# A change to a kernel

A Trainium2 kernel in raw Bass. Each change is traced through the code before it is run; then its result is given, and at the end why.

## The inputs

From the reference program:

~~~python
kernel_name = 'mk_conv_attn_hybrid_d2_conv_nchw384_r2_262ab9'
~~~

The reference program's inputs, by name, type and shape:

~~~text
x: float32 [32, 192, 32, 32]
L0_conv_w_qkv: float32 [576, 192]
L0_conv_b_qkv: float32 [576]
L0_conv_temperature: float32 [8, 1, 1]
L0_conv_w_proj: float32 [192, 192]
L0_conv_b_proj: float32 [192]
L1_attn_Wq: float32 [192, 192]
L1_attn_Wk: float32 [192, 192]
L1_attn_Wv: float32 [192, 192]
L1_ffn_W1: float32 [768, 192]
L1_ffn_b1: float32 [768]
L1_ffn_W2: float32 [192, 768]
L1_ffn_b2: float32 [192]
~~~

## The kernel

This version passes the check below. Parts that the changes do not touch are left out, as marked.

~~~python
from contextlib import ExitStack
import numpy as np
import concourse.bass as bass
from concourse import mybir
F32 = mybir.dt.float32
F16 = mybir.dt.float16
BF16 = mybir.dt.bfloat16
ALU = mybir.AluOpType
ACT = mybir.ActivationFunctionType
AX = mybir.AxisListType
RMAX = bass.bass_isa.ReduceOp.max
RADD = bass.bass_isa.ReduceOp.add
P = 128
C = 192
CH = C // 2
NTOK = 1024
TT = NTOK // P
XH = 8
XD = C // XH
NH = 6
D = C // NH
HID = 4 * C
MH = HID // P
NGROUPS = 5
LN_EPS = 1e-5
Q_EPS = 1e-5
QB = 128.0
NORM_EPS2 = 1e-24
MASKED = -1e30
WTOP = 16.0
UNITS = NH * TT
TRIPLES = UNITS // 3
CHUNKS = [(n, c0, min(4, (n % 24) // 3 + 1 - c0)) for n in range(UNITS) for c0 in range(0, (n % 24) // 3 + 1, 4)]
PT_PER = len(CHUNKS) // 2
LAST_SLOT = 3 * (TRIPLES - 1) + 7
STEPS = ["xt0", "xt1", "xt2", "xt3", "g0", "g1", "wg0", "wg1", "na", "u", "mt", "t0", "t1", "t2", "t3",
         "z0", "z1", "z2", "z3", "qk0", "qk1", "qk2", "qk3", "qk4", "qk5", "v0", "v1", "v2", "v3"]
FREES = {"wg0": 2, "wg1": 2, "mt": 2}
FRONT_STEPS = len(STEPS)
FRONT_FREES = sum(FREES.get(s, 1) for s in STEPS)
def freed(step):
    return sum(FREES.get(s, 1) for s in STEPS[:STEPS.index(step) + 1])
SLOTS = {"xt0": 0, "xt1": 1, "xt2": 2, "xt3": 3, "g0a": 4, "g0": 5, "g1a": 6, "g1": 7, "wg0": 9, "wg1": 10,
         "na": 12, "u": 18, "mt": 20, "t0": 22, "t1": 23, "t2": 24, "t3": 25, "z0": 32, "z1": 33, "z2": 34,
         "z3": 35, "qk0": 36, "qk1": 37, "qk2": 38, "qk3": 39, "qk4": 40, "qk5": 41, "v0": 42, "v1": 43,
         "v2": 44, "v3": 45}
SMALL_SLOTS = {"norms": 13, "logits": 14, "xexp": 15, "attn": 16, "ln_stats": 26, "ln_norm": 29, "ln_lo": 30}
def hybrid_kernel(nc, x, wa, wb, wv, wpt, bp, temp, w3, w1, b1, w2, b2, out):
    B = x.shape[0]
    GS = B // NGROUPS
    assert GS % 2 == 0 and B - NGROUPS * GS == 2
    ctx = ExitStack()
    with ctx:
        def sb(name, shape, dt=F32):
            return ctx.enter_context(nc.sbuf_tensor(name, shape, dt))
        def sem(name):
            return ctx.enter_context(nc.semaphore(name))
        ident = sb("ident", [P, P])
        ident16 = sb("ident16", [P, P], F16)
# ... lines 60 to 64 left out
        WT = sb("WT", [CH + 1, 2, 2 * C])
        WV = sb("WV", [CH, 2, C + 1])
        WPT = sb("WPT", [CH, 2, C])
        IADD = sb("IADD", [CH + 1, 2, C])
# ... lines 69 to 75 left out
        B2 = sb("B2", [P, 2, C])
        sc = sb("sc", [P, 64])
        X = sb("X", [CH + 1, 2, NTOK])
        XT = sb("XT", [P, TT, C + 1])
        Z = XT[:, :, 0:C]
        zt = sb("zt", [P, 3, NTOK], F16)
        small = zt[:, :, :].rearrange("p a b -> p (a b)").bitcast(F32)
        G = small[0:CH + 1, 0:2 * (C + 1)].rearrange("p (a b) -> p a b", a=2)
        TK = small[0:CH + 1, 386:386 + 2 * C].rearrange("p (a b) -> p a b", a=2)
        U = small[0:CH, 770:770 + 2 * C].rearrange("p (a b) -> p a b", a=2)
        LOG = small[0:CH, 1154:1154 + 2 * CH].rearrange("p (a b) -> p a b", a=2)
        ATT = sb("ATT", [CH, 2, CH])
        NK = sb("NK", [CH, C + 2])
        MT = sb("MT", [CH + 1, 2, C])
        hi_z = sb("hi_z", [P, 3 * NTOK], F16)
        QKH = hi_z[:, :].rearrange("p (a b) -> p a b", a=3)
        zcat = hi_z[:, :].rearrange("p (a b) -> p a b", a=TT)
        PROD = hi_z[0:CH + 1, :].bitcast(F32)[:, 0:4 * C].rearrange("p (a b) -> p a b", a=2)
        T0 = sb("T0", [P, 2, TT, C])
        QS0 = sb("QS0", [P, NH, NTOK], F16)
        KS0 = sb("KS0", [P, NH, NTOK], F16)
        V0 = sb("V0", [P, TT, C])
        odd = sb("odd", [P, GS * 3 * NTOK if GS * 3 * NTOK > 18432 else 18432], F16)
        QS1 = odd[:, 0:6144].rearrange("p (a b) -> p a b", a=NH)
        KS1 = odd[:, 6144:12288].rearrange("p (a b) -> p a b", a=NH)
        QKL = odd[:, 12288:15360].rearrange("p (a b) -> p a b", a=3)
        V1 = odd[:, 15360:18432].bitcast(F32).rearrange("p (a b) -> p a b", a=TT)
        QS, KS, V = [QS0, QS1], [KS0, KS1], [V0, V1]
# ... lines 104 to 108 left out
        PS = work[:, 0:2048].rearrange("p (a b) -> p a b", a=2)
        PTS = work[:, 2048:6144].rearrange("p (a b) -> p a b", a=4)
        H = work[:, :].rearrange("p (h m n) -> p h m n", h=2, m=MH)
        JUNK = work[:, 0:2048].rearrange("p (a b) -> p a b", a=4)
        OS = work[0:CH, 0:2048].rearrange("p (h c n) -> p h c n", h=2, c=2)
        OT = work[:, 2048:2048 + 2 * 4 * C].rearrange("p (h n) -> p h n", h=2)
# ... lines 115 to 122 left out
        scratch = T1[:, :, :, :].rearrange("p a b c -> p (a b c)")
        W3f = sb("W3f", [P, 3, 3 * C]) if GS < 6 else scratch[:, 0:1728].rearrange("p (a b) -> p a b", a=3)
        W1f = sb("W1f", [P, 3, HID]) if GS < 6 else scratch[:, 1728:4032].rearrange("p (a b) -> p a b", a=3)
        W1c = sb("W1c", [P, 3, HID]) if GS < 6 else scratch[:, 4032:6336].rearrange("p (a b) -> p a b", a=3)
        W2f = sb("W2f", [P, MH, C]) if GS < 6 else scratch[:, 6336:7488].rearrange("p (a b) -> p a b", a=MH)
        W2c = sb("W2c", [P, MH, C]) if GS < 6 else scratch[:, 7488:8640].rearrange("p (a b) -> p a b", a=MH)
        amax, wscale, vback = sc[:, 0:3], sc[:, 3:6], sc[:, 6:7]
        qkback, qkprod = sc[:, 7:8], sc[:, 8:9]
        sum1, sum2 = sc[:, 10:15], sc[:, 15:20]
        run1, run2, gam1, gam2 = sc[:, 20:21], sc[:, 21:22], sc[:, 22:23], sc[:, 23:24]
        ge, gr, r1, c1 = sc[:, 24:25], sc[:, 25:26], sc[:, 26:27], sc[:, 27:28]
        ge2, gr2, r2, c2, c2n = sc[:, 28:29], sc[:, 29:30], sc[:, 30:31], sc[:, 31:32], sc[:, 32:33]
        clip_hi, clip_lo, rb1 = sc[:, 33:39], sc[:, 39:45], sc[:, 45:51]
        rqt = sc[0:CH, 51:53]
        xmax, xsum = sc[0:CH, 53:55], sc[0:CH, 55:57]
        rsum3 = sc[:, 57:60]
        xrec = sc[0:CH, 60:62]
        half = sc[:, 62:63]
        S = ctx.enter_context(nc.psum_tensor("S", [P, 2, 1024], F32))
        PT = [ctx.enter_context(nc.psum_tensor(f"PT{i}", [P, 512], F32)) for i in range(2)]
        OUT = ctx.enter_context(nc.psum_tensor("OUT", [P, 512], F32))
        FR = ctx.enter_context(nc.psum_tensor("FR", [P, 512], F32))
        Y = [S[:, i // 2, 512 * (i % 2):512 * (i % 2) + 512] for i in range(4)]
        ZP = [FR, OUT]
# ... lines 147 to 152 left out
        x_in = sem("x_in")
        front_full = sem("front_full")
        front_free = sem("front_free")
        norm2_made = sem("norm2_made")
        rnorm_made = sem("rnorm_made")
        xsoft = sem("xsoft")
        xexp_made = sem("xexp_made")
        ln_step = sem("ln_step")
        rstd_made = sem("rstd_made")
        zlo_made = sem("zlo_made")
        qkhi_made = sem("qkhi_made")
        qklo_made = sem("qklo_made")
        stacked = sem("stacked")
        scores_full = sem("scores_full")
        max_made = sem("max_made")
        exp_made = sem("exp_made")
        probs_read = sem("probs_read")
        pt_full = [sem(f"pt_full{i}") for i in range(2)]
        pt_free = [sem(f"pt_free{i}") for i in range(2)]
        pv_made = sem("pv_made")
        oT_made = sem("oT_made")
        o_back = sem("o_back")
        t1_step = sem("t1_step")
        ln2_step = sem("ln2_step")
        rstd2_made = sem("rstd2_made")
# ... lines 178 to 198 left out
        def groups(e, body, tail):
            with e.Fori(0, NGROUPS) as g:
                with e.Fori(0, GS // 2) as p:
                    body(e.snap(g * (GS // 2) + p), p)
                tail(g)
        LAST = NGROUPS * GS // 2
        def after(pair, u, per, n):
            return pair * (2 * per) + (u * per + n)
        def front_of(slot, run, parts):
            for name, at in parts:
                if at == slot:
                    run(name)
        def alone(e):
            e.sem_inc(passed, 1)
        block = ctx.enter_context(nc.Block())
        @block.sync
        def _(sp):
            for dst, src in ((WT[0:CH + 1, 0, :], wa), (WT[0:CH, 1, :], wb), (WV[:, :, :], wv), (WPT[:, :, :], wpt),
                             (tempc[:, :], temp), (W3f[:, :, :], w3), (W1f[:, :, :], w1), (B1[:, :], b1),
                             (W2f[:, :, :], w2), (B2[:, :, :], b2)):
                sp.dma_start(dst, src).then_inc(w_in, 16)
            sp.wait_ge(cst_made, 11)
            sp.dma_start(IADD[CH:CH + 1, 0, :], bp).then_inc(bias_in, 16)
            def load_x(b):
                sp.dma_start(X[0:CH, :, :], x[b].rearrange("(c p) n -> p c n", p=CH)).then_inc(x_in, 16)
            def front(pair, u, more):
                if more:
                    sp.wait_ge(front_full, after(pair, u, FRONT_STEPS, STEPS.index("t3") + 1))
                    load_x(pair * 2 + (u + 1))
                for m in range(3):
                    sp.wait_ge(qklo_made, after(pair, u, 6, 2 * m + 2))
                    for r in range(4):
                        i = 4 * m + r
                        stack = (QS if i < NH else KS)[u % 2]
                        srcs = (QKH, QKL, QKH, QKL) if i < NH else (QKH, QKH, QKL, QKL)
                        for part in range(4):
                            sp.dma_start(stack[32 * part:32 * part + 32, i % NH, :],
                                         srcs[part][32 * r:32 * r + 32, m, :]).then_inc(stacked, 16)
            def store(b, hf, n):
                sp.wait_ge(os_made, n)
                sp.dma_start(out[b].rearrange("(c p) n -> p c n", p=CH)[:, :, 512 * hf:512 * hf + 512],
                             OS[:, hf, :, :]).then_inc(stored, 16)
            sp.sem_inc(stored, 16)
            load_x(0)
            front(0, 0, True)
            def pair_body(pair, p):
                for u in range(2):
                    front(pair, u + 1, True)
            def group_tail(g):
                with sp.Fori(0, GS) as b:
                    for hf in range(2):
                        store(g * GS + b, hf, g * (2 * GS) + b * 2 + (hf + 1))
            groups(sp, pair_body, group_tail)
            front(LAST, 1, False)
            for u in range(2):
                for hf in range(2):
                    store(2 * LAST + u, hf, 4 * LAST + 2 * u + hf + 1)
            sp.wait_ge(stored, 16 * (2 * B + 1))
        @block.gpsimd
        def _(pool):
# ... lines 259 to 280 left out
            pool.wait_ge(prep, 3)
            pool.partition_all_reduce(amax, sc[:, 33:36], P, RMAX).then_inc(prep_all, 1)
            pool.wait_ge(prep, 3 + 2 * NGROUPS)
            pool.partition_all_reduce(sc[:, 10:20], sc[:, 36:46], P, RADD).then_inc(prep_all, 1)
            pool.wait_ge(prep, 3 + 2 * NGROUPS + 3)
            pool.tensor_tensor(qkback, qkprod, half, ALU.pow).then_inc(prep_all, 1)
            def front(pair, u):
                pool.wait_ge(norm2_made, after(pair, u, 1, 1))
                pool.tensor_tensor(NK[:, :], NK[:, :], halfneg[0:CH, :], ALU.pow).then_inc(rnorm_made, 1)
                pool.wait_ge(ln_step, after(pair, u, 25, 16))
                pool.tensor_tensor(rstd[:, :], mv[:, :, 1], epst[:, :], ALU.add).then_inc(rstd_made, 1)
                pool.wait_ge(rstd_made, after(pair, u, 2, 1))
                pool.tensor_tensor(rstd[:, :], rstd[:, :], halfneg[:, 0:TT], ALU.pow).then_inc(rstd_made, 1)
                pool.wait_ge(ln_step, after(pair, u, 25, 25))
                pool.tensor_tensor(zcat[:, :, C:2 * C], Z, zcat[:, :, 0:C], ALU.subtract).then_inc(zlo_made, 1)
            front(0, 0)
            def pair_body(pair, p):
                for u in range(2):
                    front(pair, u + 1)
            def group_tail(g):
                with pool.Fori(0, GS) as b:
                    ab = pool.snap(g * GS + b)
                    pool.wait_ge(ln2_step, ab * 25 + 16)
                    pool.tensor_tensor(rstd[:, :], mv[:, :, 1], epst[:, :], ALU.add).then_inc(rstd2_made, 1)
                    pool.wait_ge(rstd2_made, ab * 2 + 1)
                    pool.tensor_tensor(rstd[:, :], rstd[:, :], halfneg[:, 0:TT], ALU.pow).then_inc(rstd2_made, 1)
                    pool.wait_ge(ln2_step, ab * 25 + 25)
                    pool.tensor_tensor(zcat[:, :, C:2 * C], Z, zcat[:, :, 0:C], ALU.subtract).then_inc(z2lo_made, 1)
                pool.wait_ge(max1_step, (g + 1) * (GS * 14 + 1))
                alone(pool)
                pool.partition_all_reduce(gam1, run1, P, RMAX).then_inc(gam1_made, 1)
                pool.wait_ge(max2_step, (g + 1) * (GS * 2 + 1))
                alone(pool)
                pool.partition_all_reduce(gam2, run2, P, RMAX).then_inc(gam2_made, 1)
# ... lines 315 to 317 left out
        def _(pe):
# ... lines 319 to 323 left out
            def front_part(name, pair, u):
# ... lines 325 to 363 left out
                elif name == "u":
                    pe.wait_ge(xsoft, after(pair, u, 8, 8))
                    for j in range(2):
                        last = mm(FR[0:CH, C * j:C * j + C], ATT[:, j, :], WPT[:, j, :], start=True, stop=True)
                elif name == "mt":
                    for c, c0, m in ((0, 0, CH + 1), (1, CH + 1, CH)):
                        for j in range(2):
# ... lines 371 to 378 left out
                elif name[0] == "z":
# ... lines 380 to 382 left out
                    last = turn_z(FR, k)
                elif name.startswith("qk"):
                    i = int(name[2:])
                    m, hf = i // 2, i % 2
                    for j in range(3):
                        for w in (W3h, W3l):
                            last = mm(FR[:, :], w[:, j, P * m:P * m + P], zt[:, j, 512 * hf:512 * hf + 512],
                                      start=(j == 0 and w is W3h), stop=(j == 2 and w is W3l))
                else:
                    k = int(name[1:])
                    for t in range(2):
                        for j in range(3):
                            for w in (W3h, W3l):
                                last = mm(FR[:, C * t:C * t + C], zt[:, j, (2 * k + t) * P:(2 * k + t + 1) * P],
                                          w[:, j, 2 * C:3 * C], start=(j == 0 and w is W3h),
                                          stop=(j == 2 and w is W3l))
                last.then_inc(front_full, 1)
            def turn_z(bank, k):
                v = bank[:, :].bitcast(F16).rearrange("p (j n) -> p j n", j=4)
                for t in range(2):
                    for j in range(3):
                        last = tr(v[:, j, P * t:P * t + P], zcat[:, 2 * k + t, P * j:P * j + P], ident16[:, :])
                return last
            pe.sem_inc(ot_full, 1)
            for name in SLOTS:
                front_part(name, 0, 0)
            def attention(pair, u, with_front):
                f = u % 2
                pe.wait_ge(stacked, after(pair, u, 48 * 16, 48 * 16))
                pe.wait_ge(front_free, after(pair, u, FRONT_FREES, FRONT_FREES))
                for n in range(LAST_SLOT + 1):
                    if n < UNITS:
                        h, qt = 3 * (n // 24) + n % 3, (n % 24) // 3
                        if n >= 2:
                            pe.wait_ge(exp_made, after(pair, u, UNITS, n - 1))
                        q = QS[f][:, h, P * qt:P * qt + P]
                        w = P * (qt + 1)
                        for c0 in range(0, w, 512):
                            c1_ = min(w, c0 + 512)
                            diag = c1_ == w
                            last = mm(S[:, n % 2, c0:c1_], q, KS[f][:, h, c0:c1_], start=True, stop=not diag)
                        last = mm(S[:, n % 2, w - P:w], identb[:, :], causal[:, :], start=False, stop=True)
                        last.then_inc(scores_full, 1)
                    m = n - 2
                    if 0 <= m < UNITS:
                        pe.wait_ge(exp_made, after(pair, u, UNITS, m + 1))
                        mine = [(i, c) for i, c in enumerate(CHUNKS) if c[0] == m]
                        for i, (_, c0, k) in mine:
                            if i >= 2:
                                pe.wait_ge(pt_free[i % 2], after(pair, u, PT_PER, i // 2))
                            for j in range(k):
                                last = tr(PT[i % 2][:, P * j:P * j + P], PS[:, m % 2, P * (c0 + j):P * (c0 + j) + P],
                                          ident[:, :])
                            last.then_inc(pt_full[i % 2], 1)
                        pe.wait_ge(pt_full[mine[-1][0] % 2], after(pair, u, PT_PER, mine[-1][0] // 2 + 1))
                        pe.sem_inc(probs_read, 1)
                    if n % 3 == 2 and n >= 5 and (n - 5) // 3 < TRIPLES:
                        k = (n - 5) // 3
                        done = [i for i, c in enumerate(CHUNKS) if c[0] <= 3 * k + 2]
                        for b in range(2):
                            pe.wait_ge(pt_free[b], after(pair, u, PT_PER, sum(i % 2 == b for i in done)))
                        if k >= 1:
                            pe.wait_ge(t1_step, after(pair, u, 3 * TRIPLES, 3 * (k - 1) + 2))
                        qt = (3 * k % 24) // 3
                        for j in range(qt + 1):
                            for hh in range(3):
                                h = 3 * (k // 8) + hh
                                last = mm(OUT[32 * hh:32 * hh + 32, 0:P],
                                          V[f][:, j, D * h:D * h + D], PTS[:, (3 * k + hh) % 4, P * j:P * j + P],
                                          start=(j == 0), stop=(j == qt), tile_position=(0, 32 * hh))
                        last.then_inc(pv_made, 1)
                    if n % 3 == 1 and n >= 7 and (n - 7) // 3 < TRIPLES:
                        k = (n - 7) // 3
                        pe.wait_ge(oT_made, after(pair, u, TRIPLES, k + 1))
                        tr(OUT[:, 256:256 + CH], oT[:, k % 2, :], ident[0:CH, 0:CH]).then_inc(o_back, 1)
                    if with_front:
                        front_of(n, lambda name: front_part(name, pair, u + 1), SLOTS.items())
            def ffn1(rhs, bank, i):
                for j in range(3):
                    last = mm(bank, W1b[:, j, P * (i % 6):P * (i % 6) + P], rhs[:, j, :],
                              start=(j == 0), stop=(j == 2))
                return last
            def turn_out(src, hf):
                for c in range(2):
                    for t in range(4):
                        o = 512 * c + P * t
                        last = tr(S[0:CH, hf, o:o + P], src(t, c), ident[:, :])
                return last
            def pair_body(pair, p):
                for u in range(2):
                    attention(pair, u, True)
            def group_tail(g):
                nb = g + 1
                pe.wait_ge(t1_step, nb * (GS * 3 * TRIPLES))
                pe.wait_ge(front_free, nb * (GS * FRONT_FREES) + FRONT_FREES)
                pe.wait_ge(stacked, nb * (GS * 48 * 16) + 48 * 16)
                alone(pe)
                with pe.Fori(0, GS) as b:
                    ab = pe.snap(g * GS + b)
                    pe.wait_ge(z2lo_made, ab + 1)
                    for k in range(4):
                        if k >= 2:
                            pe.wait_ge(z2t_made, ab * 4 + (k - 1))
                        turn_z(ZP[k % 2], k).then_inc(z2t_full, 1)
                    for i in range(12):
                        if i % 6 == 0:
                            pe.wait_ge(z2t_made, ab * 4 + (2 + 2 * (i // 6)))
                        if i >= 4:
                            pe.wait_ge(abs_made, ab * 12 + (i - 3))
                        ffn1(Z2[:, b, i // 6], Y[i % 4], i).then_inc(y1_full, 1)
                pe.wait_ge(abs_made, nb * (GS * 12))
                alone(pe)
                with pe.Fori(0, GS) as b:
                    ab = pe.snap(g * GS + b)
                    for i in range(12):
                        if i >= 4:
                            pe.wait_ge(clip_made, ab * 12 + (i - 3))
                        ffn1(Z2[:, b, i // 6], Y[i % 4], i).then_inc(y_full, 1)
                    for tp in range(4):
                        hf = tp // 2
                        pe.wait_ge(gelu_made, ab * 12 + 6 * (hf + 1))
                        if tp >= 2:
                            pe.wait_ge(y2_made, ab * 4 + (tp - 1))
                        for t in range(2):
                            o = P * (2 * (tp % 2) + t)
                            for m in range(MH):
                                last = mm(PT[tp % 2][:, C * t:C * t + C], H[:, hf, m, o:o + P], W2b[:, m, :],
                                          start=(m == 0), stop=(m == MH - 1))
                        last.then_inc(y2_full, 1)
                with pe.Fori(0, GS) as b:
                    ab = pe.snap(g * GS + b)
                    for hf in range(2):
                        pe.wait_ge(o_step, ab * 4 + (2 * hf + 2))
                        if hf == 1:
                            pe.wait_ge(os_made, ab * 2 + 1)
                        turn_out(lambda t, c: OT[:, hf, C * t + CH * c:C * t + CH * c + CH], hf).then_inc(ot_full, 1)
                pe.wait_ge(os_made, nb * (2 * GS))
            groups(pe, pair_body, group_tail)
            attention(LAST, 0, True)
# ... lines 522 to 529 left out
        def _(act):
            A = nc.scalar.activation
            act.wait_ge(w_ready, 1)
            def front_part(name, pair, u):
                f = u % 2
                if name in ("g0a", "g1a", "na"):
                    return
                if name == "xexp":
                    act.wait_ge(xsoft, after(pair, u, 8, 5))
                    for j in range(2):
                        A(ATT[:, j, :], LOG[:, j, :], ACT.Exp, bias=xmax[:, j:j + 1],
                          accum_out=xsum[:, j:j + 1]).then_inc(xexp_made, 1)
                    return
                if name not in STEPS or name == "mt":
                    return
                act.wait_ge(front_full, after(pair, u, FRONT_STEPS, STEPS.index(name) + 1))
                if name.startswith("xt"):
                    k = int(name[2:])
                    o = A(XT[:, 2 * k:2 * k + 2, :], FR[:, 0:2 * (C + 1)].rearrange("p (t c) -> p t c", t=2), ACT.Copy)
                elif name in ("g0", "g1"):
                    c, m = int(name[1]), CH + 1 - int(name[1])
                    o = A(G[0:m, c, :], FR[0:m, 0:C + 1], ACT.Copy)
                elif name in ("wg0", "wg1"):
                    c, m = int(name[2]), CH + 1 - int(name[2])
                    act.wait_ge(front_free, after(pair, u, FRONT_FREES, freed(name) - 1))
                    o = A(TK[0:m, c, :], FR[0:m, C:2 * C], ACT.Copy)
                elif name == "u":
                    o = A(U[:, :, :], FR[0:CH, 0:2 * C].rearrange("p (a b) -> p a b", a=2), ACT.Copy)
                elif name[0] == "t":
                    k = int(name[1:])
                    o = A(T0[:, f, 2 * k:2 * k + 2, :], FR[:, 0:2 * C].rearrange("p (a b) -> p a b", a=2), ACT.Copy)
                elif name[0] == "z":
                    k = int(name[1:])
                    v = FR[:, :].bitcast(F16).rearrange("p (j n) -> p j n", j=4)
                    o = A(zt[:, :, 256 * k:256 * k + 256], v[:, 0:3, :], ACT.Copy)
                elif name.startswith("qk"):
                    i = int(name[2:])
                    A(QKH[:, i // 2, 512 * (i % 2):512 * (i % 2) + 512], FR[:, :], ACT.Copy,
                      scale=qkback).then_inc(qkhi_made, 1)
                    return
                else:
                    k = int(name[1:])
                    o = A(V[f][:, 2 * k:2 * k + 2, :], FR[:, 0:2 * C].rearrange("p (a b) -> p a b", a=2), ACT.Copy,
                          scale=vback)
                o.then_inc(front_free, 1)
# ... lines 575 to 578 left out
            def attention(pair, u, with_front):
                for n in range(LAST_SLOT + 1):
                    if n < UNITS:
                        act.wait_ge(max_made, after(pair, u, UNITS, n + 1))
                        if n >= 2:
                            act.wait_ge(probs_read, after(pair, u, UNITS, n - 1))
                        w = P * ((n % 24) // 3 + 1)
                        A(PS[:, n % 2, 0:w], S[:, n % 2, 0:w], ACT.Exp, bias=nmax[:, n:n + 1],
                          accum_out=rowsum[:, n:n + 1]).then_inc(exp_made, 1)
                    m = n - 2
                    for i, (m_, c0, k) in enumerate(CHUNKS):
                        if m_ == m and i % 4 == 3:
                            pt_copy(act, A, pair, u, i)
                    if n % 3 == 0 and n >= 6 and (n - 6) // 3 < TRIPLES:
                        k = (n - 6) // 3
                        act.wait_ge(pv_made, after(pair, u, TRIPLES, k + 1))
                        if k >= 2:
                            act.wait_ge(o_back, after(pair, u, TRIPLES, k - 1))
                        A(oT[:, k % 2, :], OUT[0:CH, 0:P], ACT.Copy).then_inc(oT_made, 1)
                    if with_front:
                        front_of(n, lambda name: front_part(name, pair, u + 1), order)
            def pt_copy(eng, copy, pair, u, i):
                m, c0, k = CHUNKS[i]
                eng.wait_ge(pt_full[i % 2], after(pair, u, PT_PER, i // 2 + 1))
                if m >= 4:
                    eng.wait_ge(pv_made, after(pair, u, TRIPLES, (m - 4) // 3 + 1))
                copy(PTS[:, m % 4, P * c0:P * (c0 + k)], PT[i % 2][:, 0:P * k], ACT.Copy).then_inc(pt_free[i % 2], 1)
            def put_out(hf, full):
                act.wait_ge(ot_full, full)
                A(OS[:, hf, :, :], S[0:CH, hf, :].rearrange("p (c n) -> p c n", c=2), ACT.Copy).then_inc(os_made, 1)
            def pair_body(pair, p):
                for u in range(2):
                    attention(pair, u, True)
            def group_tail(g):
                with act.Fori(0, GS) as b:
                    ab = act.snap(g * GS + b)
                    for i in range(12):
                        act.wait_ge(y1_full, ab * 12 + (i + 1))
                        if i >= 4:
                            act.wait_ge(max1_step, ab * 14 + g + (i - 3 + 1))
                        A(JUNK[:, i % 4, :], Y[i % 4], ACT.Abs, bias=B1[:, i % 6:i % 6 + 1]).then_inc(abs_made, 1)
                act.wait_ge(quant1_step, (g + 1) * 7)
                with act.Fori(0, GS) as b:
                    ab = act.snap(g * GS + b)
                    for i in range(12):
                        act.wait_ge(clip_made, ab * 12 + (i + 1))
                        h = H[:, i // 6, i % 6, :]
                        A(h, h, ACT.Gelu, bias=rb1[:, i % 6:i % 6 + 1], scale=r1).then_inc(gelu_made, 1)
                with act.Fori(0, GS) as b:
                    ab = act.snap(g * GS + b)
                    for hf in range(2):
                        if hf == 0:
                            act.wait_ge(stored, ab * 32 + 16)
                        put_out(hf, ab * 2 + (hf + 2))
                act.wait_ge(stored, (g + 1) * (GS * 32) + 16)
            groups(act, pair_body, group_tail)
            attention(LAST, 0, True)
            attention(LAST, 1, False)
            for u in range(2):
                act.wait_ge(stored, 16 * (4 * LAST + 2 * u + 1))
                for hf in range(2):
                    put_out(hf, 4 * LAST + 2 * u + hf + 2)
        @block.vector
        def _(dve):
            v = nc.vector
            dve.wait_ge(w_in, 16 * 10)
            for i in range(3):
                v.tensor_reduce(sc[:, 33 + i:34 + i], W3f[:, :, C * i:C * i + C], AX.XY, ALU.max,
                                apply_absolute_value=True).then_inc(prep, 1)
            g1 = HID // NGROUPS
            g2 = C // NGROUPS
            for g in range(NGROUPS):
                v.tensor_reduce(sc[:, 36 + g:37 + g], W1f[:, :, g1 * g:g1 * g + g1], AX.XY, ALU.add).then_inc(prep, 1)
            for g in range(NGROUPS):
                v.tensor_reduce(sc[:, 41 + g:42 + g], W2f[:, :, g2 * g:g2 * g + g2], AX.XY, ALU.add).then_inc(prep, 1)
            chain = [3 + 2 * NGROUPS]
            def link(ins):
                chain[0] += 1
                ins.then_inc(prep, 1)
                dve.wait_ge(prep, chain[0])
            dve.wait_ge(prep_all, 1)
            v.memset(half, 0.5).then_inc(prep, 1)
            chain[0] += 1
            v.tensor_scalar(amax, amax, 1e-18, None, ALU.max).then_inc(prep, 1)
            chain[0] += 1
            dve.wait_ge(prep, chain[0])
            link(v.tensor_scalar(qkprod, amax[:, 0:1], amax[:, 1:2], 1.0 / (WTOP * WTOP * float(np.sqrt(C))),
                                 ALU.mult, ALU.mult))
            link(v.reciprocal(wscale, amax))
            link(v.tensor_scalar(wscale, wscale, WTOP, None, ALU.mult))
            link(v.tensor_scalar(vback, amax[:, 2:3], 1.0 / WTOP, None, ALU.mult))
            for i in range(3):
                link(v.tensor_scalar(W3f[:, :, C * i:C * i + C], W3f[:, :, C * i:C * i + C], wscale[:, i:i + 1], None,
                                     ALU.mult))
            link(v.tensor_copy(W3h[:, :, :], W3f[:, :, :]))
            link(v.tensor_tensor(W3l[:, :, :], W3f[:, :, :], W3h[:, :, :], ALU.subtract))
            dve.wait_ge(prep_all, 2)
            link(v.tensor_scalar(sum1, sum1, 1.0 / (2 * g1 * C), None, ALU.mult))
            link(v.tensor_scalar(sum2, sum2, 1.0 / (g2 * HID), None, ALU.mult))
            link(v.memset(W1b[:, :, :], 0.0))
            link(v.memset(W2b[:, :, :], 0.0))
            for wf, wc, wbin, gs, means in ((W1f, W1c, W1b, g1, sum1), (W2f, W2c, W2b, g2, sum2)):
                for g in range(NGROUPS):
                    cols = slice(gs * g, gs * g + gs)
                    link(v.tensor_scalar(wc[:, :, cols], wf[:, :, cols], means[:, g:g + 1], None, ALU.is_lt))
                    link(v.scalar_tensor_tensor(out=wbin[:, :, cols], in0=wf[:, :, cols], scalar=means[:, g:g + 1],
                                                in1=wc[:, :, cols], op0=ALU.is_gt, op1=ALU.subtract))
            dve.wait_ge(prep_all, 3)
            dve.wait_ge(cst_made, 14)
            dve.wait_ge(bias_in, 16)
            v.memset(X[CH:CH + 1, 0, :], 1.0).then_inc(w_ready, 1)
            def layer_norm(src, step, step_base, rs_sem, rs_value, part):
                if part == "stats":
                    for t in range(TT):
                        v.bn_stats(stats[:, t, :], src(t)).then_inc(step, 1)
                    for t in range(TT):
                        dve.wait_ge(step, step_base + (t + 1))
                        alone(dve)
                        v.bn_aggr(mv[:, t, :], stats[:, t, :]).then_inc(step, 1)
                else:
                    dve.wait_ge(rs_sem, rs_value)
                    for t in range(TT):
                        v.tensor_scalar(Z[:, t, :], src(t), mv[:, t, 0:1], rstd[:, t:t + 1], ALU.subtract,
                                        ALU.mult).then_inc(step, 1)
                    dve.wait_ge(step, step_base + 24)
                    v.tensor_copy(zcat[:, :, 0:C], Z).then_inc(step, 1)
            def front_part(name, pair, u):
                f = u % 2
                if name in ("wg0", "wg1"):
                    c, m = int(name[2]), CH + 1 - int(name[2])
                    dve.wait_ge(front_full, after(pair, u, FRONT_STEPS, STEPS.index(name) + 1))
                    v.tensor_tensor(PROD[0:m, c, :], FR[0:m, 0:2 * C], WT[0:m, c, :], ALU.mult).then_inc(front_free, 1)
                elif name == "norms":
                    dve.wait_ge(front_full, after(pair, u, FRONT_STEPS, STEPS.index("na") + 1))
                    v.tensor_scalar(NK[:, :], FR[0:CH, 0:C + 2], NORM_EPS2, None, ALU.max).then_inc(norm2_made, 1)
                elif name == "logits":
                    dve.wait_ge(rnorm_made, after(pair, u, 1, 1))
                    v.tensor_tensor(rqt, NK[:, C:C + 2], tempc[:, :], ALU.mult).then_inc(xsoft, 1)
                    dve.wait_ge(xsoft, after(pair, u, 8, 1))
                    for j in range(2):
                        o = v.scalar_tensor_tensor(out=LOG[:, j, :], in0=FR[0:CH, 256 + CH * j:256 + CH * j + CH],
                                                   scalar=rqt[:, j:j + 1], in1=NK[:, CH * j:CH * j + CH],
                                                   op0=ALU.mult, op1=ALU.mult).then_inc(xsoft, 1)
                    dve.wait_ge(xsoft, after(pair, u, 8, 3))
                    dve.sem_inc(front_free, 1)
                    v.tensor_tensor(LOG, LOG, blockmask[:, :, :], ALU.add).then_inc(xsoft, 1)
                    dve.wait_ge(xsoft, after(pair, u, 8, 4))
                    v.tensor_reduce(xmax, LOG, AX.X, ALU.max, negate=True).then_inc(xsoft, 1)
                elif name == "attn":
                    dve.wait_ge(xexp_made, after(pair, u, 2, 2))
                    v.reciprocal(xrec, xsum).then_inc(xsoft, 1)
                    dve.wait_ge(xsoft, after(pair, u, 8, 6))
                    for j in range(2):
                        v.tensor_scalar(ATT[:, j, :], ATT[:, j, :], xrec[:, j:j + 1], None,
                                        ALU.mult).then_inc(xsoft, 1)
                elif name == "mt":
                    dve.wait_ge(front_full, after(pair, u, FRONT_STEPS, STEPS.index("mt") + 1))
                    for c in range(2):
                        m = CH + 1 - c
                        v.tensor_tensor(MT[0:m, c, :], FR[0:m, C * c:C * c + C], IADD[0:m, c, :],
                                        ALU.add).then_inc(front_free, 1)
                elif name in ("ln_stats", "ln_norm"):
                    if name == "ln_stats":
                        dve.wait_ge(front_free, after(pair, u, FRONT_FREES, freed("t3")))
                    layer_norm(lambda t: T0[:, f, t, :], ln_step, after(pair, u, 25, 0), rstd_made,
                               after(pair, u, 2, 2), name[3:])
                elif name.startswith("qk"):
                    i = int(name[2:])
                    dve.wait_ge(qkhi_made, after(pair, u, 6, i + 1))
                    cols = slice(512 * (i % 2), 512 * (i % 2) + 512)
                    v.scalar_tensor_tensor(out=QKL[:, i // 2, cols], in0=FR[:, :], scalar=qkback,
                                           in1=QKH[:, i // 2, cols], op0=ALU.mult,
                                           op1=ALU.subtract).then_inc(qklo_made, 1)
                    dve.wait_ge(qklo_made, after(pair, u, 6, i + 1))
                    dve.sem_inc(front_free, 1)
            order = list(SLOTS.items()) + [a for a in SMALL_SLOTS.items() if a[0] not in ("xexp", "ln_lo")]
            order.sort(key=lambda a: a[1])
            for name, _ in order:
                front_part(name, 0, 0)
            def attention(pair, u, with_front, slot):
                f = u % 2
                for n in range(LAST_SLOT + 1):
                    if n < UNITS:
                        dve.wait_ge(scores_full, after(pair, u, UNITS, n + 1))
                        w = P * ((n % 24) // 3 + 1)
                        v.tensor_reduce(nmax[:, n:n + 1], S[:, n % 2, 0:w], AX.X, ALU.max,
                                        negate=True).then_inc(max_made, 1)
                    for i, (m, c0, k) in enumerate(CHUNKS):
                        if m == n - 2 and i % 4 != 3:
                            dve.wait_ge(pt_full[i % 2], after(pair, u, PT_PER, i // 2 + 1))
                            if m >= 4:
                                dve.wait_ge(pv_made, after(pair, u, TRIPLES, (m - 4) // 3 + 1))
                            v.tensor_copy(PTS[:, m % 4, P * c0:P * (c0 + k)],
                                          PT[i % 2][:, 0:P * k]).then_inc(pt_free[i % 2], 1)
                    if n % 3 == 1 and n >= 7 and (n - 7) // 3 < TRIPLES:
                        k = (n - 7) // 3
                        base = after(pair, u, 3 * TRIPLES, 3 * k)
                        dve.wait_ge(o_back, after(pair, u, TRIPLES, k + 1))
                        v.reciprocal(rsum3, rowsum[:, 3 * k:3 * k + 3]).then_inc(t1_step, 1)
                        dve.wait_ge(t1_step, base + 1)
                        v.tensor_tensor(fin[:, :].rearrange("p (h d) -> p h d", h=3),
                                        OUT[:, 256:256 + CH].rearrange("p (h d) -> p h d", h=3),
                                        rsum3[:, 0:3].unsqueeze(2).broadcast_to([P, 3, D]), ALU.mult).then_inc(t1_step, 1)
                        dve.wait_ge(t1_step, base + 2)
                        qt, cols = k % 8, slice(CH * (k // 8), CH * (k // 8) + CH)
                        v.tensor_tensor(T1[:, slot, qt, cols], fin[:, :], T0[:, f, qt, cols],
                                        ALU.add).then_inc(t1_step, 1)
                    if with_front:
                        front_of(n, lambda name: front_part(name, pair, u + 1), order)
            def pair_body(pair, p):
                for u in range(2):
                    attention(pair, u, True, p * 2 + u)
            def group_tail(g):
                nb = g + 1
                dve.wait_ge(stacked, nb * (GS * 48 * 16) + 48 * 16)
                v.memset(run1, 0.0).then_inc(max1_step, 1)
                with dve.Fori(0, GS) as b:
                    ab = dve.snap(g * GS + b)
                    for part in ("stats", "norm"):
                        layer_norm(lambda t: T1[:, b, t, :], ln2_step, ab * 25, rstd2_made, ab * 2 + 2, part)
                    for k in range(4):
                        dve.wait_ge(z2t_full, ab * 4 + (k + 1))
                        zv = ZP[k % 2][:, :].bitcast(F16).rearrange("p (j n) -> p j n", j=4)
                        v.tensor_scalar(Z2[:, b, k // 2, :, 256 * (k % 2):256 * (k % 2) + 256], zv[:, 0:3, :], 1.0,
                                        None, ALU.mult).then_inc(z2t_made, 1)
                    base = ab * 14 + (g + 1)
                    for i in range(12):
                        dve.wait_ge(abs_made, ab * 12 + (i + 1))
                        v.tensor_reduce(gm[:, i:i + 1], JUNK[:, i % 4, :], AX.X, ALU.max).then_inc(max1_step, 1)
                    dve.wait_ge(max1_step, base + 12)
                    v.tensor_reduce(gm[:, 12:13], gm[:, 0:12], AX.X, ALU.max).then_inc(max1_step, 1)
                    dve.wait_ge(max1_step, base + 13)
                    v.tensor_tensor(run1, run1, gm[:, 12:13], ALU.max).then_inc(max1_step, 1)
                dve.wait_ge(gam1_made, nb)
                q0 = g * 7
                v.tensor_scalar(ge, gam1, Q_EPS, None, ALU.add).then_inc(quant1_step, 1)
                dve.wait_ge(quant1_step, q0 + 1)
                v.reciprocal(gr, ge).then_inc(quant1_step, 1)
                v.tensor_scalar(c1, ge, (QB - Q_EPS) / QB, None, ALU.mult).then_inc(quant1_step, 1)
                dve.wait_ge(quant1_step, q0 + 2)
                v.tensor_scalar(r1, gr, QB, None, ALU.mult).then_inc(quant1_step, 1)
                dve.wait_ge(quant1_step, q0 + 4)
                v.tensor_scalar(clip_hi, B1[:, :], -1.0, c1, ALU.mult, ALU.add).then_inc(quant1_step, 1)
                v.tensor_scalar(clip_lo, B1[:, :], -1.0, c1, ALU.mult, ALU.subtract).then_inc(quant1_step, 1)
                v.tensor_scalar(rb1, B1[:, :], r1, None, ALU.mult).then_inc(quant1_step, 1)
                dve.wait_ge(quant1_step, q0 + 7)
                v.memset(run2, 0.0).then_inc(max2_step, 1)
                with dve.Fori(0, GS) as b:
                    ab = dve.snap(g * GS + b)
                    for i in range(12):
                        dve.wait_ge(y_full, ab * 12 + (i + 1))
                        v.tensor_scalar(H[:, i // 6, i % 6, :], Y[i % 4], clip_hi[:, i % 6:i % 6 + 1],
                                        clip_lo[:, i % 6:i % 6 + 1], ALU.min, ALU.max).then_inc(clip_made, 1)
                    for tp in range(4):
                        dve.wait_ge(y2_full, ab * 4 + (tp + 1))
# ... lines 834 to 838 left out
                    alone(dve)
                    v.tensor_reduce(gm[:, 13:14], Y2[:, b], AX.XY, ALU.max,
                                    apply_absolute_value=True).then_inc(max2_step, 1)
                    dve.wait_ge(max2_step, base + 1)
                    v.tensor_tensor(run2, run2, gm[:, 13:14], ALU.max).then_inc(max2_step, 1)
                dve.wait_ge(gam2_made, nb)
                q0 = g * 5
                v.tensor_scalar(ge2, gam2, Q_EPS, None, ALU.add).then_inc(quant2_step, 1)
                dve.wait_ge(quant2_step, q0 + 1)
                v.reciprocal(gr2, ge2).then_inc(quant2_step, 1)
                v.tensor_scalar(c2, ge2, (QB - Q_EPS) / QB, None, ALU.mult).then_inc(quant2_step, 1)
                v.tensor_scalar(c2n, ge2, -(QB - Q_EPS) / QB, None, ALU.mult).then_inc(quant2_step, 1)
                dve.wait_ge(quant2_step, q0 + 4)
                v.tensor_scalar(r2, gr2, QB, None, ALU.mult).then_inc(quant2_step, 1)
                dve.wait_ge(quant2_step, q0 + 5)
                alone(dve)
                with dve.Fori(0, GS) as b:
                    ab = dve.snap(g * GS + b)
                    for hf in range(2):
                        dve.wait_ge(ot_full, ab * 2 + 1)
                        v.tensor_scalar(OT[:, hf, :], Y2[:, b, hf, :], c2, c2n, ALU.min, ALU.max).then_inc(o_step, 1)
                        dve.wait_ge(o_step, ab * 4 + (2 * hf + 1))
                        v.scalar_tensor_tensor(out=OT[:, hf, :], in0=OT[:, hf, :], scalar=r2, in1=T1H[:, b, hf, :],
                                               op0=ALU.mult, op1=ALU.add).then_inc(o_step, 1)
            groups(dve, pair_body, group_tail)
            attention(LAST, 0, True, 0)
            attention(LAST, 1, False, 1)
def kernel(x, L0_conv_w_qkv, L0_conv_b_qkv, L0_conv_temperature, L0_conv_w_proj, L0_conv_b_proj, L1_attn_Wq,
           L1_attn_Wk, L1_attn_Wv, L1_ffn_W1, L1_ffn_b1, L1_ffn_W2, L1_ffn_b2):
    import concourse.bacc as bacc
    from concourse.bass_utils import run_bass_kernel_spmd as run
    (x, wqkv, bqkv, temp, wp, bp, wq, wk, wv, w1, b1, w2, b2) = [np.asarray(a) for a in (
        x, L0_conv_w_qkv, L0_conv_b_qkv, L0_conv_temperature, L0_conv_w_proj, L0_conv_b_proj, L1_attn_Wq,
        L1_attn_Wk, L1_attn_Wv, L1_ffn_W1, L1_ffn_b1, L1_ffn_W2, L1_ffn_b2)]
    B = x.shape[0]
    wt = wqkv.T
    stack = lambda a: np.concatenate([a, a], 0).reshape(3, P, -1).transpose(1, 0, 2)
    v_rows, v_bias = wqkv[2 * C:3 * C], bqkv[2 * C:3 * C][:, None]
    arrays = {
        "x": x.reshape(B, C, NTOK),
        "wa": np.concatenate([wt[0:CH, 0:2 * C], bqkv[None, 0:2 * C]], 0),
        "wb": wt[CH:C, 0:2 * C],
        "wv": np.concatenate([v_rows[:, 0:CH], v_bias, v_rows[:, CH:C]], 1).reshape(2, CH, C + 1).transpose(1, 0, 2),
        "wpt": wp.T.reshape(2, CH, C).transpose(1, 0, 2),
        "bp": bp[None, :],
        "temp": np.repeat(temp.reshape(XH), XD).reshape(2, CH).T,
        "w3": stack(np.concatenate([wq, wk, wv], 1)),
        "w1": stack(w1.T),
        "b1": b1.reshape(MH, P).T,
        "w2": w2.T.reshape(MH, P, C).transpose(1, 0, 2),
        "b2": np.broadcast_to(b2, (P, 2, C)),
    }
    arrays = {f"in_{k}": np.ascontiguousarray(a) for k, a in arrays.items()}
    nc = bacc.Bacc("TRN2", target_bir_lowering=False, num_devices=1)
    args = [nc.dram_tensor(k, a.shape, F32, kind="ExternalInput").ap() for k, a in arrays.items()]
    out = nc.dram_tensor("out_y", (B, C, NTOK), F32, kind="ExternalOutput").ap()
    hybrid_kernel(nc, *args, out)
    r = run(nc, [arrays], core_ids=[0])
    return r.results[0]["out_y"].reshape(x.shape)
~~~

## The check

Each version is built for the chip and then run in the instruction-level simulator with its race detector on. The run must end, and the outputs must be finite and agree with the reference within bounds. A version can fail by a data race, a semaphore race, a deadlock, NaN or inf, wrong values, a read of memory that it has not written, or a refusal by the build. The simulator fills memory that was never written with NaN and refuses most reads of bytes that still belong to an earlier tile.

## Change 1, to the kernel above

~~~diff
--- before.py
+++ after.py
@@ -32,6 +32,7 @@
 TRIPLES = UNITS // 3
 CHUNKS = [(n, c0, min(4, (n % 24) // 3 + 1 - c0)) for n in range(UNITS) for c0 in range(0, (n % 24) // 3 + 1, 4)]
 PT_PER = len(CHUNKS) // 2
+STACKS = 8 * 16
 LAST_SLOT = 3 * (TRIPLES - 1) + 7
 STEPS = ["xt0", "xt1", "xt2", "xt3", "g0", "g1", "wg0", "wg1", "na", "u", "mt", "t0", "t1", "t2", "t3",
          "z0", "z1", "z2", "z3", "qk0", "qk1", "qk2", "qk3", "qk4", "qk5", "v0", "v1", "v2", "v3"]
@@ -41,10 +42,10 @@
 def freed(step):
     return sum(FREES.get(s, 1) for s in STEPS[:STEPS.index(step) + 1])
 SLOTS = {"xt0": 0, "xt1": 1, "xt2": 2, "xt3": 3, "g0a": 4, "g0": 5, "g1a": 6, "g1": 7, "wg0": 9, "wg1": 10,
-         "na": 12, "u": 18, "mt": 20, "t0": 22, "t1": 23, "t2": 24, "t3": 25, "z0": 32, "z1": 33, "z2": 34,
-         "z3": 35, "qk0": 36, "qk1": 37, "qk2": 38, "qk3": 39, "qk4": 40, "qk5": 41, "v0": 42, "v1": 43,
-         "v2": 44, "v3": 45}
-SMALL_SLOTS = {"norms": 13, "logits": 14, "xexp": 15, "attn": 16, "ln_stats": 26, "ln_norm": 29, "ln_lo": 30}
+         "na": 11, "u": 16, "mt": 17, "t0": 18, "t1": 19, "t2": 20, "t3": 21, "z0": 27, "z1": 28, "z2": 29,
+         "z3": 30, "qk0": 31, "qk1": 32, "qk2": 33, "qk3": 34, "qk4": 35, "qk5": 36, "v0": 37, "v1": 38,
+         "v2": 39, "v3": 40}
+SMALL_SLOTS = {"norms": 12, "logits": 13, "xexp": 14, "attn": 15, "ln_stats": 22, "ln_norm": 24}
 def hybrid_kernel(nc, x, wa, wb, wv, wpt, bp, temp, w3, w1, b1, w2, b2, out):
     B = x.shape[0]
     GS = B // NGROUPS
@@ -162,7 +163,7 @@
         zlo_made = sem("zlo_made")
         qkhi_made = sem("qkhi_made")
         qklo_made = sem("qklo_made")
-        stacked = sem("stacked")
+        stacked = [sem(f"stacked{i}") for i in range(2)]
         scores_full = sem("scores_full")
         max_made = sem("max_made")
         exp_made = sem("exp_made")
@@ -225,15 +226,12 @@
                 if more:
                     sp.wait_ge(front_full, after(pair, u, FRONT_STEPS, STEPS.index("t3") + 1))
                     load_x(pair * 2 + (u + 1))
-                for m in range(3):
-                    sp.wait_ge(qklo_made, after(pair, u, 6, 2 * m + 2))
-                    for r in range(4):
-                        i = 4 * m + r
-                        stack = (QS if i < NH else KS)[u % 2]
-                        srcs = (QKH, QKL, QKH, QKL) if i < NH else (QKH, QKH, QKL, QKL)
+                sp.wait_ge(qklo_made, after(pair, u, 6, 6))
+                for grp in range(2):
+                    for r, stack, srcs in ((grp, QS, (QKH, QKL, QKH, QKL)), (2 + grp, KS, (QKH, QKH, QKL, QKL))):
                         for part in range(4):
-                            sp.dma_start(stack[32 * part:32 * part + 32, i % NH, :],
-                                         srcs[part][32 * r:32 * r + 32, m, :]).then_inc(stacked, 16)
+                            sp.dma_start(stack[u % 2][32 * part:32 * part + 32, 3 * grp:3 * grp + 3, :],
+                                         srcs[part][32 * r:32 * r + 32, :, :]).then_inc(stacked[grp], 16)
             def store(b, hf, n):
                 sp.wait_ge(os_made, n)
                 sp.dma_start(out[b].rearrange("(c p) n -> p c n", p=CH)[:, :, 512 * hf:512 * hf + 512],
@@ -408,11 +406,12 @@
                 front_part(name, 0, 0)
             def attention(pair, u, with_front):
                 f = u % 2
-                pe.wait_ge(stacked, after(pair, u, 48 * 16, 48 * 16))
                 pe.wait_ge(front_free, after(pair, u, FRONT_FREES, FRONT_FREES))
                 for n in range(LAST_SLOT + 1):
                     if n < UNITS:
                         h, qt = 3 * (n // 24) + n % 3, (n % 24) // 3
+                        if n % 24 == 0:
+                            pe.wait_ge(stacked[n // 24], after(pair, u, STACKS, STACKS))
                         if n >= 2:
                             pe.wait_ge(exp_made, after(pair, u, UNITS, n - 1))
                         q = QS[f][:, h, P * qt:P * qt + P]
@@ -475,7 +474,8 @@
                 nb = g + 1
                 pe.wait_ge(t1_step, nb * (GS * 3 * TRIPLES))
                 pe.wait_ge(front_free, nb * (GS * FRONT_FREES) + FRONT_FREES)
-                pe.wait_ge(stacked, nb * (GS * 48 * 16) + 48 * 16)
+                for st in stacked:
+                    pe.wait_ge(st, nb * (GS * STACKS) + STACKS)
                 alone(pe)
                 with pe.Fori(0, GS) as b:
                     ab = pe.snap(g * GS + b)
@@ -642,8 +642,10 @@
         def _(dve):
             v = nc.vector
             dve.wait_ge(w_in, 16 * 10)
-            for i in range(3):
-                v.tensor_reduce(sc[:, 33 + i:34 + i], W3f[:, :, C * i:C * i + C], AX.XY, ALU.max,
+            qk = W3f[:, :, 0:2 * C].rearrange("p j (m s d) -> p j m s d", m=3, s=2)
+            kinds = (qk[:, :, :, 0, :], qk[:, :, :, 1, :], W3f[:, :, 2 * C:3 * C])
+            for i, w in enumerate(kinds):
+                v.tensor_reduce(sc[:, 33 + i:34 + i], w, AX.XY if i == 2 else AX.XYZ, ALU.max,
                                 apply_absolute_value=True).then_inc(prep, 1)
             g1 = HID // NGROUPS
             g2 = C // NGROUPS
@@ -667,9 +669,8 @@
             link(v.reciprocal(wscale, amax))
             link(v.tensor_scalar(wscale, wscale, WTOP, None, ALU.mult))
             link(v.tensor_scalar(vback, amax[:, 2:3], 1.0 / WTOP, None, ALU.mult))
-            for i in range(3):
-                link(v.tensor_scalar(W3f[:, :, C * i:C * i + C], W3f[:, :, C * i:C * i + C], wscale[:, i:i + 1], None,
-                                     ALU.mult))
+            for i, w in enumerate(kinds):
+                link(v.tensor_scalar(w, w, wscale[:, i:i + 1], None, ALU.mult))
             link(v.tensor_copy(W3h[:, :, :], W3f[:, :, :]))
             link(v.tensor_tensor(W3l[:, :, :], W3f[:, :, :], W3h[:, :, :], ALU.subtract))
             dve.wait_ge(prep_all, 2)
@@ -751,7 +752,7 @@
                                            op1=ALU.subtract).then_inc(qklo_made, 1)
                     dve.wait_ge(qklo_made, after(pair, u, 6, i + 1))
                     dve.sem_inc(front_free, 1)
-            order = list(SLOTS.items()) + [a for a in SMALL_SLOTS.items() if a[0] not in ("xexp", "ln_lo")]
+            order = list(SLOTS.items()) + [a for a in SMALL_SLOTS.items() if a[0] != "xexp"]
             order.sort(key=lambda a: a[1])
             for name, _ in order:
                 front_part(name, 0, 0)
@@ -790,7 +791,8 @@
                     attention(pair, u, True, p * 2 + u)
             def group_tail(g):
                 nb = g + 1
-                dve.wait_ge(stacked, nb * (GS * 48 * 16) + 48 * 16)
+                for st in stacked:
+                    dve.wait_ge(st, nb * (GS * STACKS) + STACKS)
                 v.memset(run1, 0.0).then_inc(max1_step, 1)
                 with dve.Fori(0, GS) as b:
                     ab = dve.snap(g * GS + b)
@@ -882,7 +884,8 @@
         "wpt": wp.T.reshape(2, CH, C).transpose(1, 0, 2),
         "bp": bp[None, :],
         "temp": np.repeat(temp.reshape(XH), XD).reshape(2, CH).T,
-        "w3": stack(np.concatenate([wq, wk, wv], 1)),
+        "w3": stack(np.concatenate([w[:, D * h:D * h + D] for m in range(3) for w in (wq, wk) for h in (m, 3 + m)]
+                                   + [wv], 1)),
         "w1": stack(w1.T),
         "b1": b1.reshape(MH, P).T,
         "w2": w2.T.reshape(MH, P, C).transpose(1, 0, 2),
~~~

### Trace

1. Hunks in diff order.
 - `STACKS = 8 * 16` is added.
 - `SLOTS` and `SMALL_SLOTS` move from "na" onward; "ln_lo" goes.
 - `stacked` becomes two semaphores.
 - SP `front` waits once for six `qklo_made`, then issues 16 DMAs of three column blocks each instead of 48.
 - PE `attention` drops the wait at its head and waits `stacked[n // 24]` at n = 0 and 24.
 - The PE and DVE group tails wait both semaphores.
 - DVE prep uses 4-D views `kinds` of `W3f`; the `order` filter drops "ln_lo".
 - The host reorders the columns of `w3`.

2. Host columns. For m, then (wq, wk), then heads (m, 3+m), 32 columns each: block m is [q_m, q_{3+m}, k_m, k_{3+m}], 128 columns. The rearrange `"p j (m s d) -> p j m s d", m=3, s=2` over 384 columns gives d = 64, so s=0 is the q half and s=1 the k half. The shape is [128, 3, 3, 64]: three free dims, reduced with `AX.XYZ`. The scaling is in place over an identical pattern. Every column of q, k and v is scaled once; `prep` counts stay 3 and 3 links. The values agree with `amax[:, 0:1]`, `amax[:, 1:2]` in `qkprod`.

3. Stack DMAs. QKH rows 32r of matrix m: r=0 is q head m, r=1 q head 3+m, r=2 k head m, r=3 k head 3+m. For grp=0 the pairs are (0, QS) and (2, KS), destination heads 0..2; for grp=1, (1, QS) and (3, KS), heads 3..5. The shapes [32, 3, 1024] match on both sides. PE head `h = 3 * (n // 24) + n % 3` uses heads 0..2 for n < 24 and 3..5 for n ≥ 24. Each group makes 8 DMAs, so 128 = `STACKS`; `after(pair, u, STACKS, STACKS)` is 128 for the first attention, 256 for the second. The tail value `nb * (GS * STACKS) + STACKS` counts nb * GS attentions plus the one front run ahead. Each wait asks for the full count of all DMAs issued so far on that semaphore: the next front's stacks wait on six `qklo_made` reached after slot 36, past the n = 24 wait. No early completion from a later batch can fill it.

4. Slots: could the compression deadlock? "u" on PE slot 16 waits `xsoft` 8, made by DVE "attn" at 15, which waits `xexp_made` from ACT at 14, which waits `xsoft` 5 from DVE "logits" at 13. Each engine needs the scores up to its own slot, which PE issued before its front part of that slot. "mt" at 17 follows `U` from ACT at 16. "ln_stats" at 22 follows ACT "t3" at 21. "ln_norm" at 24 waits `rstd_made` from Pool, which hangs only on `ln_step`. "z0" at 27 follows. No cycle is visible; PE lines 325 to 363 and 371 to 382 are left out.

5. Now the removed wait. Formerly PE waited all 48 DMAs of front u before any matmul of attention u, hence before any front part of u+1. What else writes the DMA sources, QKH (`hi_z`) and QKL (`odd`)? The aliases printed are `zcat = hi_z[...]` and `PROD = hi_z[0:CH + 1, :].bitcast(F32)[:, 0:4 * C]`.

6. `zcat`: DVE writes it in "ln_norm" at slot 24. In iteration n = 24 DVE first does `dve.wait_ge(scores_full, after(pair, u, UNITS, n + 1))`, needing score 24, which PE issues after waiting `stacked[1]`. PE waited `stacked[0]` at n = 0. So both halves are read before zcat is written, and Pool's half waits `ln_step` 25 after that. That one is ordered. The next QKH write, ACT at slot 31, and QKL write on DVE are past n = 24 on PE too.

7. `PROD`: written by `v.tensor_tensor(PROD[0:m, c, :], FR[0:m, 0:2 * C], WT[0:m, c, :], ALU.mult)` for "wg0" at slot 9 and "wg1" at slot 10, unmoved. Take attention(0, 0), front (0, 1). m = 97 for wg0: partitions 0..96, c = 0, fp32 columns 0..383, which are f16 columns 0..767 of `hi_z`. For wg1, partitions 0..95, f16 columns 768..1535. The grp=1 DMAs read QKH partitions 32..63 (r=1) and 96..127 (r=3), all m, all 3072 f16 columns. The same bytes: partitions 32..63, columns 0..1535.

8. Is there an order between those reads and this write? DVE waits `front_full` for wg0, given by PE at slot 9. PE has passed only `stacked[0]` ≥ 128; `stacked[1]` comes at n = 24. DVE's own waits up to slot 9 are `scores_full`, `pt_full`, `pv_made`, `o_back`, `t1_step`, none downstream of `stacked[1]`.

9. Could the x load supply it? In SP `front(0, 0, True)` `load_x(1)` is issued before the stack DMAs, so its completion says nothing about them. Could queue order help, grp=0 and grp=1 both leaving from SP? The Trainium skill's DMA page says completion is not FIFO per issuing engine and that only the completion semaphore of a DMA orders what follows, so `stacked[0]` at 128 does not cover grp=1. Could unseen PE front lines wait on `stacked`? They are untouched by the diff, and the name is now a list that a scalar wait would not accept; a correct use would have had to be changed. `front_free` at attention start counts DVE and ACT releases, not DMAs.

10. So DVE overwrites QKH rows 32..63 while the grp=1 DMAs may still read them, with nothing ordering the two. The former head wait was the order that closed this, and it is gone. Timing may let the DMAs land early in practice, but a race detector does not need the bytes to change.

11. Other reuse: destinations QS/KS[(u+1) % 2] were last read in attention u-1, before PE reached slot 36 of u. The tails wait both semaphores before `odd` is reused. Those hold.

12. Weighing: views, counts and slots hold; the unordered PROD write against the second stack group's reads of `hi_z` is met in the first attention, at slot 9, on every schedule as a missing order. The forecast is a data race in SBUF between DVE and the DMA queues.

Verdict before the run: it fails with a data race (chance of passing: 6 in 100).

### Result

The version failed with a data race.

~~~text
RaceCondition: Single-core race (core 0)
WRITE(hi_z) without proper synchronization with prior op READ(hi_z) that updates stacked1 to 48, but this WRITE only waited on stacked1 >= 0. The prior op is SDMA packets on HWDGE queue of SP (qSPDynamicHW) engines 0,1,2,3,4,5,6,7,8,9,10,11,12,13,14,15 (#23 on engine 0).
Prior Instruction I-79 :  SP DMACopy out=[dt.float16@QS0_set+396288:[[6144, 32], [1, 3072]]] in=[dt.float16@hi_z_set+98304:[[3072, 32], [1, 3072]]] queue=qSPDynamicHW mode=Copy oob_is_err=True cce_op=AluOpType.bypass single_packet=False ant_dge_precooked=False  update:S[stacked1]+=16
Current Instruction I-7928 : DVE TensorTensor wait:S[front_full]>=R[DVE_tmp_7925] out=[dt.float32@hi_z_set:[[1536, 97], [1, 384]]] in=[dt.float32@FR_set:[[512, 97], [1, 384]], dt.float32@WT_set:[[768, 97], [1, 384]]] op=AluOpType.mult  update:S[front_free]++1
~~~

## Trying a fix

Steps 7 and 8 found it: I-7928 is the "wg0" PROD write at slot 9, and I-79 is a grp=1 read of QKH, which raises stacked1. DVE needs the full stacked[1] count of the preceding fronts before it writes PROD; "wg1" follows in program order.

~~~diff
--- before.py
+++ after.py
@@ -709,4 +709,6 @@
                     c, m = int(name[2]), CH + 1 - int(name[2])
                     dve.wait_ge(front_full, after(pair, u, FRONT_STEPS, STEPS.index(name) + 1))
+                    if u > 0:
+                        dve.wait_ge(stacked[1], after(pair, u, STACKS, 0))
                     v.tensor_tensor(PROD[0:m, c, :], FR[0:m, 0:2 * C], WT[0:m, c, :], ALU.mult).then_inc(front_free, 1)
                 elif name == "norms":
~~~

For attention (0, 0) the next front has u = 1, so the wait asks for 128, all eight grp=1 DMAs; later fronts add 128 each. Those DMAs depend only on the earlier front, so no cycle arises, and the next batch follows this wait through qklo_made. Group 0 is ordered through scores_full. The remaining risk is a fault in the compressed slots or left-out lines that the early stop hid. Chance of passing: 88 in 100.

The patched version passed the check.

The run confirms that the added wait closes the race and that no second fault shows in the simulator; the patched version was not run on a chip. It cures the fault, and gives up part of the overlap: the last moment for the second stack group moves from slot 24 to slot 9. "Those DMAs depend only on the earlier front" is too narrow: SP also passes `sp.wait_ge(os_made, n)` between groups.

## Why change 1 failed

The deciding rule is the Trainium skill's DMA page: the ordering that a kernel author has is a DMA's completion semaphore at its full count. `stacked[0]` counts none of the grp=1 DMAs, and no other order held DVE's write back.

In the passing kernel, `pe.wait_ge(stacked, after(pair, u, 48 * 16, 48 * 16))` stood at the head of `attention`, so the `front_full` that DVE waits on carried the order.

The order is missing on a chip too. Corrupted heads 3 and 4 are possible there, since `PROD` ends at f16 column 1535 and head 5 starts at column 2048; whether the timing strikes was not tried.

The trace in hindsight. The forecast was right, by the real cause. Steps 7 and 8 decided it.

Three false phrases, harmless. Step 1: "4-D views `kinds`". The third, `W3f[:, :, 2 * C:3 * C]`, is 3-D, [128, 3, 192], which is why it keeps `AX.XY`. Step 4: Pool "hangs only on `ln_step`". In program order it first passes `pool.wait_ge(norm2_made, after(pair, u, 1, 1))`, which adds no cycle. Step 9: "only the completion semaphore of a DMA orders what follows" is too strict, since within one ring a later packet's write comes after an earlier packet's read; that gives no order here, because the grp=0 DMAs are issued before the grp=1 DMAs. Step 7's list of shared bytes is also short by one row: "wg0" writes partition 96, which the r=3 DMA reads, in f16 columns 0..767. The verdict does not depend on these.

The other numbers recount: 16 DMAs, 128 per semaphore, f16 columns 0..767 and 768..1535.

Steps 4 and 9 touched left-out PE lines. The message's "only waited on stacked1 >= 0" settles step 9: nothing unseen supplied the order. The patched version, which keeps the slots and column order, settles steps 2 and 4 for the simulator. No second fault was named.

To carry over. When a wait on a DMA semaphore is split and part of it moved later, list every write to the DMA's source and every use of its destination, aliases such as `PROD` included, that the early wait ordered, directly or through another engine. Check that each still follows every part that touches its bytes, by that part's full count or by another order that holds.
